# A change to a kernel

A Trainium2 kernel in Tile for eight cores. Each change is traced through the code before it is run; then its result is given, and at the end why.

## The inputs

From the reference program:

~~~python
kernel_name = 'mk_flamingo_gated_d1_seqx_r4_ed6da2'
~~~

The reference program's inputs, by name, type and shape, before any split over the cores:

~~~text
x: bfloat16 [8, 512, 512]
ctx_2048: bfloat16 [8, 1601, 512]
g_xattn: bfloat16 [1]
g_ffn: bfloat16 [1]
L0_xattn_wq: bfloat16 [512, 512]
L0_xattn_bq: bfloat16 [512]
L0_xattn_wkv: bfloat16 [1024, 512]
L0_xattn_bkv: bfloat16 [1024]
L0_xattn_wp: bfloat16 [512, 512]
L0_xattn_bp: bfloat16 [512]
L0_ffn_gate_w: bfloat16 [32, 512]
L0_ffn_gate_bias: bfloat16 [32]
L0_ffn_w1: bfloat16 [32, 512, 256]
L0_ffn_w2: bfloat16 [32, 256, 512]
L0_ffn_w3: bfloat16 [32, 512, 256]
L0_ffn_shared_gate: bfloat16 [512, 512]
L0_ffn_shared_up: bfloat16 [512, 512]
L0_ffn_shared_down: bfloat16 [512, 512]
~~~

## The kernel

This version passes the check below. Parts that the changes do not touch are left out, as marked.

~~~python
import numpy as np
import concourse.bass as bass
import concourse.tile as tile
from concourse import mybir
BF = mybir.dt.bfloat16
F16 = mybir.dt.float16
F32 = mybir.dt.float32
I32 = mybir.dt.int32
U32 = mybir.dt.uint32
ALU = mybir.AluOpType
ACTF = mybir.ActivationFunctionType
AX = mybir.AxisListType
PSUM = bass.MemoryType.PSUM
GROUPS = [list(range(8))]
MAGIC = 12582912.0
M = 1601
MT = 13
LAST = M - 12 * 128
NP = 6
LAG = 3
BG = 4
TW = 4
SHIFT = 10.0
ALLAX = ("core_a", "core_b", "hbm")
def input_shard_spec():
    return {
        "x": (ALLAX, None, None),
        "ctx_2048": (ALLAX, None, None),
        "L0_ffn_w1": (ALLAX, None, None),
        "L0_ffn_w2": (ALLAX, None, None),
        "L0_ffn_w3": (ALLAX, None, None),
    }
def mrows(i):
    return 128 if i < 12 else LAST
def kernel(tc, ins, outs):
    nc = tc.nc
    V, A, G, T, SY = nc.vector, nc.scalar, nc.gpsimd, nc.tensor, nc.sync
    out = outs[0]
    ms_cm = tc.manual_schedule(engines={mybir.EngineType.PE, mybir.EngineType.SP})
    ms_cm.__enter__()
    cst_cm = tc.tile_pool(name="cst", bufs=1)
    cst = cst_cm.__enter__()
    wk_cm = tc.tile_pool(name="wk", bufs=2)
    wk = wk_cm.__enter__()
    sm_cm = tc.tile_pool(name="sm", bufs=4)
    sm = sm_cm.__enter__()
    att_cm = tc.tile_pool(name="att", bufs=1)
    att = att_cm.__enter__()
    ap_cm = tc.tile_pool(name="ap", bufs=2, reuse_waits="tile")
    ap = ap_cm.__enter__()
    hd_cm = tc.tile_pool(name="hd", bufs=1)
    hd = hd_cm.__enter__()
    cin = ins["ctx_2048"][0, :, :]
    xs = cst.tile([128, 4, 512], BF, name="xs")
    xin = ins["x"].rearrange("b (t p) c -> p (b t) c", p=128)
    wq = hd.tile([128, 4, 512], BF, name="wq")
    wqin = ins["L0_xattn_wq"].rearrange("(t p) c -> p t c", p=128)
    wqT = att.tile([128, 4, 512], BF, name="wqT", tag="wqT")
    wq0 = att.tile([128, 4, 256], BF, name="wq0")
    wk0 = att.tile([128, 4, 256], BF, name="wk0")
    wkvT = att.tile([128, 4, 1024], BF, name="wkvT", tag="wkvT")
    ctxT = att.tile([128, 4, MT * 128], BF, name="ctxT", tag="ctxT")
    wkvin = ins["L0_xattn_wkv"]
    ctx = hd.tile([128, 4, 512], BF, name="ctx")
    wkv = hd.tile([128, 512], BF, name="wkv")
    SY.dma_start(out=xs[:, 0, :], in_=xin[:, 0, :])
    A.dma_start(out=wq[:, 0, :], in_=wqin[:, 0, :])
    SY.dma_start(out=wkv[:], in_=wkvin[0:128, :])
    SY.dma_start(out=ctx[:], in_=cin[0:512, :].rearrange("(t p) c -> p t c", p=128))
    SY.dma_start(out=xs[:, 1:4, :], in_=xin[:, 1:4, :])
    SY.dma_start(out=wq[:, 1:4, :], in_=wqin[:, 1:4, :])
    for k in range(4):
        SY.dma_start_transpose(out=wkvT[:, k, 128:1024], in_=wkvin[128:1024, k * 128:(k + 1) * 128])
    for k in range(4):
        SY.dma_start_transpose(out=ctxT[:, k, 512:1600], in_=cin[512:1600, k * 128:(k + 1) * 128])
    bqc = cst.tile([128, 4], BF, name="bqc")
    gg = cst.tile([128, 2], BF, name="gg")
    with nc.allow_non_contiguous_dma(reason="bias columns"):
        A.dma_start(out=bqc[:], in_=ins["L0_xattn_bq"][:].rearrange("(t p) -> p t", p=128))
    with nc.allow_non_contiguous_dma(reason="last row"):
        SY.dma_start(out=ctxT[:, :, 1600:1601], in_=cin[1600:1601, :].rearrange("o (k p) -> p k o", p=128))
    bvb = cst.tile([128, 512], BF, name="bvb")
    SY.dma_start(out=bvb[:], in_=ins["L0_xattn_bkv"][512:1024].unsqueeze(0).to_broadcast([128, 512]))
    SY.dma_start(out=gg[:, 0:1], in_=ins["g_xattn"][:].unsqueeze(0).to_broadcast([128, 1]))
    SY.dma_start(out=gg[:, 1:2], in_=ins["g_ffn"][:].unsqueeze(0).to_broadcast([128, 1]))
    bpb = cst.tile([128, 512], BF, name="bpb")
    SY.dma_start(out=bpb[:], in_=ins["L0_xattn_bp"][:].unsqueeze(0).to_broadcast([128, 512]))
    gbb = cst.tile([128, 32], BF, name="gbb")
    SY.dma_start(out=gbb[:], in_=ins["L0_ffn_gate_bias"][:].unsqueeze(0).to_broadcast([128, 32]))
    wp = hd.tile([128, 4, 512], BF, name="wp")
    SY.dma_start(out=wp[:], in_=ins["L0_xattn_wp"].rearrange("(t p) c -> p t c", p=128))
    gw = cst.tile([32, 512], BF, name="gw")
    SY.dma_start(out=gw[:], in_=ins["L0_ffn_gate_w"][:, :])
    nshift = cst.tile([128, 1], F32, name="nshift")
    V.memset(nshift[:], -SHIFT)
    warm = cst.tile([128, 1], F32, name="warm")
    A.activation(warm[:], nshift[:], ACTF.Exp)
    magic = cst.tile([128, 1], F32, name="magic")
    V.memset(magic[:], MAGIC)
    Di = cst.tile([128, 128], I32, name="Di")
    G.iota(Di[:], pattern=[[1, 128]], base=0, channel_multiplier=-1)
    mhalf = cst.tile([128, 1], F32, name="mhalf")
    G.memset(mhalf[:], -0.5)
    D = cst.tile([128, 128], BF, name="D")
    V.tensor_copy(D[:], Di[:])
    ident = cst.tile([128, 128], BF, name="ident")
    V.tensor_single_scalar(ident[:], D[:], 0.0, op=ALU.is_equal)
    ident32 = cst.tile([128, 128], F32, name="ident32")
    V.tensor_copy(ident32[:], ident[:])
    ones32 = cst.tile([128, 128], F32, name="ones32")
    G.memset(ones32[:], 1.0)
    tri = cst.tile([128, 128], BF, name="tri")
    ones = cst.tile([128, 128], BF, name="ones")
    it32i = cst.tile([128, 32], I32, name="it32i")
    G.iota(it32i[:], pattern=[[1, 32]], base=0, channel_multiplier=0)
    it32 = cst.tile([128, 32], F32, name="it32")
    pid = G.partition_id()
    rowi = cst.tile([128, 1], I32, name="rowi")
    G.iota(rowi[:], pattern=[[0, 1]], base=0, channel_multiplier=1)
    rowf = cst.tile([128, 1], F32, name="rowf")
    zt = cst.tile([128, 128], BF, name="zt")
    dup = cst.tile([128, 2, 2, 2, 32], F32, name="dup")
    for pp_ in range(2):
        V.tensor_copy(dup[:, pp_], ident32[:, 64 * pp_:64 * pp_ + 64].rearrange("x (a d) -> x a d", d=32).unsqueeze(2).to_broadcast([128, 2, 2, 32]))
    lowi = cst.tile([128, 1], I32, name="lowi")
    V.tensor_single_scalar(lowi[:], rowi[:], 32, op=ALU.bitwise_and)
    nlow = cst.tile([128, 1], F32, name="nlow")
    V.tensor_copy(nlow[:], lowi[:])
    V.tensor_single_scalar(nlow[:], nlow[:], -1.0 / 32.0, op=ALU.mult)
    sb2 = cst.tile([128, 8, 2], F32, name="sb2")
    ggf = cst.tile([128, 2], F32, name="ggf")
    tg = cst.tile([128, 2], F32, name="tg")
    tgfh = cst.tile([128, 1], F32, name="tgfh")
    hall = nc.dram_tensor("hall", [4, 8, 128, 512], BF)
    yall = nc.dram_tensor("yall", [4096 + 128, 512], BF)
    tabi = cst.tile([128, 8, 8], I32, name="tabi")
    G.iota(tabi[:], pattern=[[1, 8], [-1, 8]], base=0, channel_multiplier=0)
    tab = cst.tile([128, 8, 8], F32, name="tab")
    m8 = cst.tile([128, 8], F32, name="m8")
    rbi = cst.tile([128, 8, 4], I32, name="rbi")
    G.iota(rbi[:], pattern=[[128, 8], [1024, 4]], base=0, channel_multiplier=0)
    rbt = cst.tile([128, 32], F32, name="rbt")
    ohA = cst.tile([128, 4, 4, 32], F32, name="ohA")
    lpA = cst.tile([128, 4, 4], F32, name="lpA")
    wA = cst.tile([128, 4, 4], F32, name="wA")
    rbA = cst.tile([128, 4, 4], F32, name="rbA")
    flag = cst.tile([128, 1], I32, name="flag")
    nbad = cst.tile([128, 1], F32, name="nbad")
    rzA = cst.tile([128, 4, 4, 4], F32, name="rzA")
    srcf = cst.tile([128, 4], F32, name="srcf")
    it128 = cst.tile([128, 128], BF, name="it128")
    idacc = cst.tile([128, 64], BF, name="idacc")
    sgw = cst.tile([128, 32], F32, name="sgw")
    amq = cst.tile([128, 4, 4], F32, name="amq")
    pidf = cst.tile([128, 1], F32, name="pidf")
    def tg_prep():
        G.memset(ones[:], 1.0)
        G.memset(zt[:], 0.0)
        for k in range(4):
            SY.dma_start(out=yall[4096:4224, k * 128:(k + 1) * 128], in_=zt[:])
        G.tensor_single_scalar(tab[:], tabi[:], 0, op=ALU.is_gt)
        G.tensor_copy(m8[:], tab[:, bass.ds(pid, 1), :].rearrange("p o b -> p (o b)"))
        G.tensor_copy(rbt[:], rbi[:].rearrange("p a b -> p (a b)"))
        V.tensor_reduce(out=pidf[:], in_=m8[:], axis=AX.X, op=ALU.add)
        for t in range(4):
            G.tensor_single_scalar(srcf[:, t:t + 1], pidf[:], 8.0 * t, op=ALU.add)
        G.tensor_single_scalar(tri[:], D[:], 0.0, op=ALU.is_gt)
        G.tensor_copy(it32[:], it32i[:])
        G.tensor_copy(rowf[:], rowi[:])
        V.tensor_single_scalar(it128[:], D[:], rowf[:], op=ALU.add)
        G.tensor_copy(ggf[:], gg[:])
        A.activation(tg[:], ggf[:], ACTF.Tanh)
        G.tensor_single_scalar(tgfh[:], tg[:, 1:2], 0.5, op=ALU.mult)
    def run(*gens):
        gens = list(gens)
        while gens:
            for gn in list(gens):
                try:
                    next(gn)
                except StopIteration:
                    gens.remove(gn)
    def g_stats(src, tagp, res):
        st = sm.tile([128, 6], F32, name="st", tag="st" + tagp)
        V.bn_stats(st[:], src)
        yield
        mv = sm.tile([128, 2], F32, name="mv", tag="mv" + tagp)
        V.bn_aggr(mv[:], st[:])
        yield
        ve = sm.tile([128, 1], F32, name="ve", tag="ve" + tagp)
        V.tensor_single_scalar(ve[:], mv[:, 1:2], 1e-5, op=ALU.add)
        rstd = sm.tile([128, 1], F32, name="rstd", tag="rs" + tagp)
        G.tensor_tensor(out=rstd[:], in0=ve[:], in1=mhalf[:], op=ALU.pow)
        yield
        res["ln"] = (mv, rstd)
    def layer_stats(src, tagp):
        r = {}
        run(g_stats(src, tagp, r))
        return r["ln"]
    def round_clamp(src, inv, dst, eng):
        r1 = wk.tile([128, 512], F32, name="r1", tag="r1")
        if eng is A:
            A.activation(r1[:], src, ACTF.Identity, scale=inv, bias=magic[:])
        else:
            eng.tensor_scalar(out=r1[:], in0=src, scalar1=inv, scalar2=MAGIC, op0=ALU.mult, op1=ALU.add)
        for _ in range(1 if eng is V else 3):
            yield
        V.tensor_scalar(out=dst, in0=r1[:], scalar1=-MAGIC, scalar2=127.0, op0=ALU.add, op1=ALU.min)
        yield
    def diag_of(s):
        sdg = sm.tile([128, 128], F32, name="sdiag", tag="sdiag", bufs=4)
        V.tensor_single_scalar(sdg[:], ident32[:], s, op=ALU.mult)
        return sdg
    def g_quant(src, tagp, res):
        am = sm.tile([128, 1], F32, name="am", tag="am" + tagp)
        V.tensor_reduce(out=am[:], in_=src, axis=AX.X, op=ALU.max, apply_absolute_value=True)
        for _ in range(1):
            yield
        V.tensor_single_scalar(am[:], am[:], 127.0 * 1e-8, op=ALU.max)
        yield
        inv = sm.tile([128, 1], F32, name="inv", tag="inv" + tagp)
        V.reciprocal(inv[:], am[:])
        yield
        V.tensor_single_scalar(inv[:], inv[:], 127.0, op=ALU.mult)
        s = sm.tile([128, 1], F32, name="s", tag="s" + tagp)
        V.tensor_single_scalar(s[:], am[:], 1.0 / 127.0, op=ALU.mult)
        yield
        res["q"] = (s, inv)
    def quant_scale(src, tagp):
        r = {}
        run(g_quant(src, tagp, r))
        return r["q"]
    def weight_scale(wt, o0, o1, s, inv, tagp):
        n = o1 - o0
        am = sm.tile([128, n], F32, name="am", tag="wam" + tagp, bufs=1)
        for o in range(o0, o1):
            V.tensor_reduce(out=am[:, o - o0:o - o0 + 1], in_=wt[:, o, :], axis=AX.X, op=ALU.max, apply_absolute_value=True)
            yield
        sh = sm.tile([128, n], BF, name="wsh", tag="wsh" + tagp, bufs=1)
        lo = sm.tile([128, n], F32, name="wlo", tag="wlo" + tagp, bufs=1)
        r = sm.tile([128, n], F32, name="wr", tag="wr" + tagp, bufs=1)
        V.tensor_single_scalar(s, am[:], 1.0 / 127.0, op=ALU.mult)
        yield
        for it in range(2):
            V.tensor_copy(sh[:], s)
            yield
# ... lines 246 to 258 left out
        f = sm.tile([128, n], F32, name="wf", tag="wf" + tagp, bufs=1)
# ... lines 260 to 271 left out
    q2 = att.tile([128, 8, 512], F16, name="q2", tag="q2")
    KT2 = att.tile([128, 8, MT * 128], F16, name="KT2", tag="KT2")
    Va = att.tile([128, MT, 16, 33], F16, name="Va", tag="Va")
    xqT = att.tile([128, 4, 512], BF, name="xqT", tag="xqT")
    sxb = att.tile([128, 512], F32, name="sxb")
    wpT = cst.tile([128, 4, 512], BF, name="wpT")
    swp = cst.tile([128, 512], F32, name="swp")
    gwT = cst.tile([128, 4, 32], F32, name="gwT")
    swq = cst.tile([128, 4, 2], F32, name="swq")
    V.tensor_copy(swq[:, :, 1], bqc[:])
    invq = cst.tile([128, 4], F32, name="invq")
    swpc = cst.tile([128, 4], F32, name="swpc")
    invp = cst.tile([128, 4], F32, name="invp")
    osb = [None] * 4
    base = cst.tile([128, 4, 512], F32, name="base")
    selb = cst.tile([128, 4, 32], BF, name="selb")
    ps_cm = tc.tile_pool(name="ps", bufs=2, space=PSUM)
    ps = ps_cm.__enter__()
    pS_cm = tc.tile_pool(name="pS", bufs=2, space=PSUM)
    pS = pS_cm.__enter__()
    pA_cm = tc.tile_pool(name="pA", bufs=2, space=PSUM)
    pA = pA_cm.__enter__()
    def transpose4(src_fn, dst, rows=128, eng=None, clamp=False):
        pt = ps.tile([128, 4, 128], src_fn(0).dtype, name="pt", tag="m")
        for k in range(4):
            T.transpose(pt[:, k, :rows], src_fn(k), ident[:rows, :rows])
        if clamp:
            V.tensor_single_scalar(dst, pt[:, :, :rows], -127.0, op=ALU.max)
        elif eng is A:
            A.copy(dst, pt[:, :, :rows])
        else:
            V.tensor_copy(dst, pt[:, :, :rows])
    def bcast_row(sdg, dst, scalar=None):
        psx = ps.tile([128, 128], F32, name="psx", tag="m")
        T.matmul(psx[:], ones32[:], sdg[:], start=True, stop=True)
        if scalar is None:
            V.tensor_copy(dst, psx[:])
        else:
            V.tensor_single_scalar(dst, psx[:], scalar, op=ALU.mult)
    pre = {}
    def wq_pre(o0, o1, eng):
        yield from weight_scale(wq, o0, o1, swq[:, o0:o1, 0], invq[:, o0:o1], "q%d" % o0)
        for o in range(o0, o1):
            wqd = wk.tile([128, 512], BF, name="wqd", tag="wqd%d" % o, bufs=1)
            yield from round_clamp(wq[:, o, :], invq[:, o:o + 1], wqd[:], eng)
            pre["wq", o] = wqd
            yield
    def wq_prep(o):
# ... lines 320 to 322 left out
        pt = ps.tile([128, 4, 128], BF, name="pt", tag="m")
# ... lines 324 to 329 left out
        pd = ps.tile([128, 2, 2], F32, name="pd", tag="m")
# ... lines 331 to 333 left out
    def wp_pre():
        yield from weight_scale(wp, 0, 4, swpc[:], invp[:], "p")
        for o in range(4):
            wpd = wk.tile([128, 512], BF, name="wpd", tag="wpd%d" % o, bufs=1)
            yield from round_clamp(wp[:, o, :], invp[:, o:o + 1], wpd[:], G)
            pre["wp", o] = (wpd, diag_of(swpc[:, o:o + 1]))
            yield
    def wp_prep(o):
        bg_done("pwp")
        wpd, sdg = pre["wp", o]
        transpose4(lambda k: wpd[:, k * 128:(k + 1) * 128], wpT[:, :, o * 128:(o + 1) * 128], clamp=True)
        bcast_row(sdg, swp[:, o * 128:(o + 1) * 128], tg[:, 0:1])
    def x_pre(t, eng):
        r = {}
        yield from g_stats(xs[:, t, :], "x", r)
        mv, rstd = r["ln"]
        xn = wk.tile([128, 512], F32, name="xn", tag="xn")
        V.tensor_scalar(out=xn[:], in0=xs[:, t, :], scalar1=mv[:, 0:1], scalar2=rstd[:], op0=ALU.subtract, op1=ALU.mult)
        yield
        yield from g_quant(xn[:], "x", r)
        s, inv = r["q"]
        xq = wk.tile([128, 512], BF, name="xq", tag="xq", bufs=4)
        yield from round_clamp(xn[:], inv[:], xq[:], eng)
        pre["x", t] = (diag_of(s[:]), xq)
    def x_prep(t):
        if t:
            bg_done("px%d" % t)
        sdg, xq = pre["x", t]
        transpose4(lambda k: xq[:, k * 128:(k + 1) * 128], xqT[:, :, t * 128:(t + 1) * 128], clamp=True)
        bcast_row(sdg, sxb[:, t * 128:(t + 1) * 128])
    def dup_cols(dst, src):
        dv = dst.rearrange("p k (h r d) -> p k h r d", r=2, d=32)
        for r in range(2):
            V.tensor_copy(dv[:, :, :, r, :], src.rearrange("p k (h d) -> p k h d", d=32))
    def q_dup(pr, t0, t1):
        n = (t1 - t0) * 128
        pq = ps.tile([128, 512], F32, name="pq", tag="m")
        for k in range(4):
            T.matmul(pq[:, :n], wq0[:, k, pr * 128:(pr + 1) * 128], xqT[:, k, t0 * 128:t1 * 128], start=(k == 0), stop=(k == 3))
        qf = wk.tile([128, 512], F32, name="qf", tag="qf", bufs=1)
        V.scalar_tensor_tensor(out=qf[:, :n], in0=pq[:, :n], scalar=sb2[:, pr, 0:1], in1=sxb[:, t0 * 128:t1 * 128], op0=ALU.mult, op1=ALU.mult)
        qh = wk.tile([128, 512], F16, name="qh", tag="qh")
        V.tensor_single_scalar(qh[:, :n], qf[:, :n], sb2[:, pr, 1:2], op=ALU.add)
        V.scalar_tensor_tensor(out=qf[:, :n], in0=qh[:, :n], scalar=nlow[:], in1=qf[:, :n], op0=ALU.mult, op1=ALU.add)
        V.tensor_single_scalar(q2[:, pr, t0 * 128:t1 * 128], qf[:, :n], sb2[:, pr, 1:2], op=ALU.add)
    def q_proj(g, t0, t1):
        n = (t1 - t0) * 128
        pq = ps.tile([128, 512], F32, name="pq", tag="m")
        for k in range(4):
            T.matmul(pq[:, :n], wqT[:, k, g * 128:(g + 1) * 128], xqT[:, k, t0 * 128:t1 * 128], start=(k == 0), stop=(k == 3))
        qf = wk.tile([128, 512], F32, name="qf", tag="qf", bufs=1)
        V.scalar_tensor_tensor(out=qf[:, :n], in0=pq[:, :n], scalar=swq[:, g, 0:1], in1=sxb[:, t0 * 128:t1 * 128], op0=ALU.mult, op1=ALU.mult)
        qh = wk.tile([128, 2, 512], F16, name="qh", tag="qh2")
        V.tensor_single_scalar(qh[:, 0, :n], qf[:, :n], swq[:, g, 1:2], op=ALU.add)
        V.scalar_tensor_tensor(out=qh[:, 1, :n], in0=qf[:, :n], scalar=swq[:, g, 1:2], in1=qh[:, 0, :n], op0=ALU.add, op1=ALU.subtract)
        for h in range(4):
            for r in range(2):
                p0 = 64 * (h % 2) + 32 * r
                SY.dma_start(out=q2[p0:p0 + 32, 2 * g + h // 2, t0 * 128:t1 * 128], in_=qh[32 * h:32 * h + 32, r, :n])
    def k_dup(pr, c, eng=None):
        n = 512 if c < 3 else LAST
        pk = ps.tile([128, 512], F32, name="pk", tag="m")
        for k in range(4):
            T.matmul(pk[:, :n], wk0[:, k, pr * 128:(pr + 1) * 128], ctxT[:, k, c * 512:c * 512 + n], start=(k == 0), stop=(k == 3))
        (A.copy if eng is A else V.tensor_copy)(KT2[:, pr, c * 512:c * 512 + n], pk[:, :n])
    ktg = {}
    def k_proj(g, c):
        n = 512 if c < 3 else LAST
        if c == 0:
            ktg[g] = att.tile([128, MT * 128], F16, name="KTg", tag="KTg", bufs=1)
        pk = ps.tile([128, 512], F32, name="pk", tag="m")
# ... lines 405 to 407 left out
        if c == 3:
            for h in range(4):
                for r in range(2):
                    p0 = 64 * (h % 2) + 32 * r
                    SY.dma_start(out=KT2[p0:p0 + 32, 2 * g + h // 2, 0:M], in_=ktg[g][32 * h:32 * h + 32, 0:M])
    def v_proj(g, c):
        mts = list(range(c * 4, min(c * 4 + 4, MT)))
        r = 128 if c < 3 else LAST
        pv = ps.tile([128, 4, 128], F32, name="pv", tag="m")
        for j, i in enumerate(mts):
            for k in range(4):
                T.matmul(pv[:r, j, :], ctxT[:, k, i * 128:i * 128 + r], wkvT[:, k, 512 + g * 128:512 + (g + 1) * 128], start=(k == 0), stop=(k == 3))
        n = len(mts)
        (A.copy if g == 0 else V.tensor_copy)(Va[:r, c * 4:c * 4 + n, g * 4:g * 4 + 4, 0:32], pv[:r, 0:n, :].rearrange("p j (h d) -> p j h d", d=32))
    SCALE = 1.0 / float(np.sqrt(32.0))
    side = []
    done = set()
    def add(tag, fn, *args):
        side.append((tag, fn, args))
    def pop():
        if side:
            tag, fn, args = side.pop(0)
            fn(*args)
            done.add(tag)
    def need(*tags):
        for tag in tags:
            while tag not in done:
                assert side, tag
                pop()
    def base_prep():
        tbp = wk.tile([128, 512], F32, name="tbp", tag="xn")
        V.tensor_single_scalar(tbp[:], bpb[:], tg[:, 0:1], op=ALU.mult)
        for t in range(4):
            V.tensor_tensor(out=base[:, t, :], in0=xs[:, t, :], in1=tbp[:], op=ALU.add)
    mw = {}
    def gw_prep():
        transpose4(lambda k: gw[:, k * 128:(k + 1) * 128], gwT[:], rows=32)
        pw = ps.tile([128, 32], F32, name="pw", tag="m")
        for k in range(4):
            T.matmul(pw[:], ones32[:], gwT[:, k, :], start=(k == 0), stop=(k == 3))
        V.tensor_copy(sgw[:], pw[:])
    def expert_tiles():
        mw["w"] = (att.tile([128, 4, 4, 256], BF, name="w1", tag="wkvT"), mw["pool"].tile([128, 4, 2, 512], BF, name="w2", tag="w2"),
                   att.tile([128, 4, 4, 256], BF, name="w3", tag="ctxT"))
        w1, w2, w3 = mw["w"]
        for e in range(4):
            SY.dma_start(out=w1[:, e], in_=ins["L0_ffn_w1"][e].rearrange("(k p) f -> p k f", p=128))
            SY.dma_start(out=w3[:, e], in_=ins["L0_ffn_w3"][e].rearrange("(k p) f -> p k f", p=128))
            SY.dma_start(out=w2[:, e], in_=ins["L0_ffn_w2"][e].rearrange("(k p) f -> p k f", p=128))
    def expert_weights():
        hd_cm.__exit__(None, None, None)
        mw["cm"] = tc.tile_pool(name="mw", bufs=1)
        mw["pool"] = mw["cm"].__enter__()
        expert_tiles()
        sh["sd"] = mw["pool"].tile([128, 4, 512], BF, name="sd")
        SY.dma_start(out=sh["sd"][:], in_=ins["L0_ffn_shared_down"].rearrange("(t p) c -> p t c", p=128))
    def ffn_weights():
        sh["sg"] = att.tile([128, 4, 512], BF, name="sg", tag="xqT")
        sh["su"] = att.tile([128, 4, 512], BF, name="su", tag="wqT")
        for n in ("sg", "su"):
            SY.dma_start(out=sh[n][:], in_=ins["L0_ffn_shared_" + {"sg": "gate", "su": "up"}[n]].rearrange("(t p) c -> p t c", p=128))
    sh = {}
    def run_(fn, *a):
        run(fn(*a))
    pt = ps.tile([128, 4, 128], BF, name="pt", tag="m")
# ... lines 473 to 488 left out
    def bg(tag, gn):
        bgs.append([tag, gn])
# ... lines 491 to 503 left out
    def bg_done(tag):
        while tag not in done:
            assert bgs, tag
            bg_step(1)
    def chain(*items):
        for tag, gn in items:
            yield from gn
            done.add(tag)
    bg("A", chain(("px1", x_pre(1, G)), ("px3", x_pre(3, G))))
# ... lines 513 to 540 left out
    def qtag(g, qt):
        if g == 0:
            return "q01" if qt else None
        return "q%d0" % g
    units = []
# ... lines 546 to 552 left out
    def unit_S(u):
# ... lines 554 to 556 left out
        if g or c:
            need("kd%d" % g if g else "k0%d" % c)
        mts = list(range(c * 4, min(c * 4 + 4, MT)))
        r = 128 if c < 3 else LAST
        S = pS.tile([128, 2, 512], F32, name="S", tag="S")
        for j, mi in enumerate(mts):
# ... lines 563 to 566 left out
    def unit_exp(u):
        g, qt, c, pair = u
        n = (min(c * 4 + 4, MT) - c * 4) * 128
        r = 128 if c < 3 else LAST
        S = live[u]
        P = ap.tile([128, 2, 512], F16, name="P", tag="P", bufs=NP)
        A.activation(P[:r, :, :n], S[:r, :, :n], ACTF.Exp, scale=SCALE, bias=nshift[:r, :])
        live[u] = P
    def unit_AV(u):
        g, qt, c, pair = u
        need("v%d%d" % (g, c))
        mts = list(range(c * 4, min(c * 4 + 4, MT)))
        r = 128 if c < 3 else LAST
        if c == 0 and pair == 0:
            avs[(g, qt)] = pA.tile([128, 4, 33], F32, name="av", tag="av")
        av = avs[(g, qt)]
        P = live.pop(u)
# ... lines 584 to 588 left out
        if c == 3 and pair == 1:
            if osb[qt] is None:
                osb[qt] = ap.tile([128, 512], F32, name="osb", tag="osb%d" % qt, bufs=1)
# ... lines 592 to 598 left out
    def tail(t):
        z = zs.setdefault(t, {})
        yield from g_quant(amq[:, t, :], "o", z)
        s, inv = z["q"]
        z["s"] = s
        oq = ap.tile([128, 512], BF, name="oq", tag="oq", bufs=1)
        yield from round_clamp(osb[t][:], inv[:], oq[:], V)
        z["oq"] = oq
        for _ in range(TW):
            yield
        oq = z["oq"]
        z["oqT"] = ap.tile([128, 4, 128], BF, name="oqT", tag="oqT", bufs=1)
        transpose4(lambda k: oq[:, k * 128:(k + 1) * 128], z["oqT"][:], clamp=True)
        yield
        for _ in range(TW):
            yield
        po = ps.tile([128, 512], F32, name="po", tag="m")
        for k in range(4):
            T.matmul(po[:], z["oqT"][:, k, :], wpT[:, k, :], start=(k == 0), stop=(k == 3))
        xt = wk.tile([128, 512], F32, name="xt", tag="xn")
# ... lines 619 to 624 left out
        for _ in range(TW - 2):
            yield
        ph = ps.tile([128, 4, 128], F32, name="ph", tag="m")
        for k in range(4):
            T.transpose(ph[:, k, :], x1[:, k * 128:(k + 1) * 128], ident32[:])
        hT32 = ap.tile([128, 4, 128], F32, name="hT32", tag="hT32", bufs=1)
        st = sm.tile([128, 6], F32, name="st", tag="sth")
# ... lines 632 to 635 left out
        mv = sm.tile([128, 2], F32, name="mv", tag="mvh")
        V.bn_aggr(mv[:], st[:])
        yield
        ve = sm.tile([128, 1], F32, name="ve", tag="veh")
        V.tensor_single_scalar(ve[:], mv[:, 1:2], 1e-5, op=ALU.add)
        rstd = sm.tile([128, 1], F32, name="rstd", tag="rsh")
        G.tensor_tensor(out=rstd[:], in0=ve[:], in1=mhalf[:], op=ALU.pow)
        nm = sm.tile([128, 1], F32, name="nmh", tag="nmh")
        V.tensor_single_scalar(nm[:], mv[:, 0:1], -1.0, op=ALU.mult)
        for _ in range(TW - 1):
            yield
        pg = ps.tile([128, 32], F32, name="pg", tag="m")
        for k in range(4):
            T.matmul(pg[:], hT32[:, k, :], gwT[:, k, :], start=(k == 0), stop=(k == 3))
        hr = sm.tile([128, 1], F32, name="hr", tag="hrh")
        V.tensor_single_scalar(hr[:], rstd[:], 0.5, op=ALU.mult)
        yield
        sc = sm.tile([128, 32], F32, name="sc", tag="sc")
# ... lines 654 to 656 left out
        hb = z.get("hb") or ap.tile([128, 512], BF, name="hb", tag="hb%d" % t, bufs=1)
# ... lines 658 to 664 left out
        scb = sm.tile([128, 32], F32, name="scb", tag="scb")
        V.tensor_tensor(out=scb[:], in0=sc[:], in1=gbb[:], op=ALU.add)
        yield
        srt = sm.tile([128, 4, 8], F32, name="srt", tag="srt")
        for gi in range(4):
            V.max(out=srt[:, gi, :], in_=scb[:, gi * 8:(gi + 1) * 8])
        gs = sm.tile([128, 8], F32, name="gs", tag="gs")
# ... lines 672 to 675 left out
        gsr = sm.tile([128, 8], F32, name="gsr", tag="gsr")
        V.max(out=gsr[:], in_=gs[:])
        yield
        gix = sm.tile([128, 8], U32, name="gix", tag="gix")
        V.max_index(out=gix[:], in_max=gsr[:], in_values=gs[:])
        yield
        gixf = sm.tile([128, 2], F32, name="gixf", tag="gixf")
        V.tensor_copy(gixf[:], gix[:, 0:2])
        yield
        gm = sm.tile([128, 2, 4], F32, name="gm", tag="gm")
        V.tensor_tensor(out=gm[:], in0=it32[:, 0:4].unsqueeze(1).to_broadcast([128, 2, 4]), in1=gixf[:].unsqueeze(2).to_broadcast([128, 2, 4]), op=ALU.is_equal)
        yield
        gmask = sm.tile([128, 4], F32, name="gmask", tag="gmask")
        V.tensor_tensor(out=gmask[:], in0=gm[:, 0, :], in1=gm[:, 1, :], op=ALU.add)
        yield
        tmp = sm.tile([128, 32], F32, name="tmp", tag="tmp")
        V.tensor_tensor(out=tmp[:].rearrange("p (g e) -> p g e", e=8), in0=scb[:].rearrange("p (g e) -> p g e", e=8), in1=gmask[:].unsqueeze(2).to_broadcast([128, 4, 8]), op=ALU.mult)
        yield
        tv = sm.tile([128, 8], F32, name="tv", tag="tv")
        V.max(out=tv[:], in_=tmp[:])
        yield
        tix = sm.tile([128, 8], U32, name="tix", tag="tix")
        V.max_index(out=tix[:], in_max=tv[:], in_values=tmp[:])
        yield
        tixf = sm.tile([128, 4], F32, name="tixf", tag="tixf")
# ... lines 701 to 707 left out
        rk = sm.tile([128, 4, 32, 2], BF, name="rk", tag="rk", bufs=1)
# ... lines 709 to 712 left out
        for _ in range(TW):
            yield
        oh, sc = z["oh"], z["sc"]
        pp = ps.tile([128, 32], F32, name="pp", tag="m")
        for u in range(t + 1):
            T.matmul(pp[:], tri[:] if u == t else ones[:], selb[:, u, :], start=(u == 0), stop=(u == t))
        pk = sm.tile([128, 4, 32], F32, name="pk2", tag="pk2", bufs=1)
        V.tensor_tensor(out=pk[:], in0=oh, in1=pp[:].unsqueeze(1).to_broadcast([128, 4, 32]), op=ALU.mult)
# ... lines 721 to 724 left out
        OHp = ap.tile([128, 4, 128], BF, name="OHp", tag="h32", bufs=1)
        V.tensor_tensor(out=OHp[:], in0=it128[:].unsqueeze(1).to_broadcast([128, 4, 128]), in1=lp.unsqueeze(2).to_broadcast([128, 4, 128]), op=ALU.is_equal)
        yield
        pi = ps.tile([128, 64], F32, name="pi", tag="m")
        for k in range(4):
            T.matmul(pi[:], OHp[:, k, :], rk[:, k].rearrange("p e c -> p (e c)"), start=(k == 0), stop=(k == 3))
        if t == 0:
            V.tensor_copy(idacc[:], pi[:])
        else:
            V.tensor_tensor(out=idacc[:], in0=pi[:], in1=idacc[:], op=ALU.add)
        yield
        hT = z.get("hT") or ap.tile([128, 4, 128], BF, name="hT", tag="hT%d" % t, bufs=1)
# ... lines 737 to 739 left out
        ww = sm.tile([128, 4, 32], F32, name="ww", tag="ww", bufs=1)
# ... lines 741 to 745 left out
        wsum = sm.tile([128, 1], F32, name="wsum", tag="wsum")
# ... lines 747 to 756 left out
        rbk = sm.tile([128, 4, 32], F32, name="rbk", tag="ww", bufs=1)
# ... lines 758 to 761 left out
    def safe_attention():
        idh = ap.tile([128, 128], F16, name="idh", tag="P", bufs=NP)
        V.tensor_copy(idh[:], ident[:])
        for qt in range(4):
            osb[qt] = ap.tile([128, 512], F32, name="osb", tag="osb%d" % qt, bufs=1)
            for h in range(16):
                p0, pr, g = 64 * (h % 2), h // 2, h // 4
                qh = q2[p0:p0 + 64, pr, qt * 128:(qt + 1) * 128]
                mx = sm.tile([128, 4], F32, name="mx", tag="mx")
                for c in range(4):
                    n = 512 if c < 3 else LAST
                    S = pM.tile([128, 512], F32, name="S1", tag="s", bufs=2)
                    T.matmul(S[:, :n], qh, KT2[p0:p0 + 64, pr, c * 512:c * 512 + n], start=True, stop=True)
                    V.tensor_reduce(out=mx[:, c:c + 1], in_=S[:, :n], axis=AX.X, op=ALU.max)
                nm = sm.tile([128, 1], F32, name="nm", tag="nm")
                V.tensor_reduce(out=nm[:], in_=mx[:], axis=AX.X, op=ALU.max)
                V.tensor_single_scalar(nm[:], nm[:], -SCALE, op=ALU.mult)
                av = pM.tile([128, 33], F32, name="av1", tag="pob")
                for c in range(4):
                    n = 512 if c < 3 else LAST
                    S = pM.tile([128, 512], F32, name="S2", tag="s", bufs=2)
                    T.matmul(S[:, :n], qh, KT2[p0:p0 + 64, pr, c * 512:c * 512 + n], start=True, stop=True)
                    P = ap.tile([128, 512], F16, name="P1", tag="P", bufs=NP)
                    A.activation(P[:, :n], S[:, :n], ACTF.Exp, scale=SCALE, bias=nm[:])
                    pt = ps.tile([128, 4, 128], F16, name="pt1", tag="m")
                    mts = list(range(c * 4, min(c * 4 + 4, MT)))
                    r = 128 if c < 3 else LAST
                    for j, mi in enumerate(mts):
                        T.transpose(pt[:r, j, :], P[:, j * 128:j * 128 + r], idh[:])
                    PT = ap.tile([128, 4, 128], F16, name="PT", tag="P", bufs=NP)
                    V.tensor_copy(PT[:r, :len(mts), :], pt[:r, :len(mts), :])
                    for j, mi in enumerate(mts):
                        T.matmul(av[:], PT[:r, j, :], Va[:r, mi, h, :], start=(mi == 0), stop=(mi == MT - 1))
                rs = sm.tile([128, 1], F32, name="rsz", tag="rsz")
# ... lines 796 to 799 left out
    def check_rows():
        okf = sm.tile([128, 64], F32, name="okf", tag="okf", bufs=1)
        rv = rzA[:].rearrange("p a b c -> p (a b c)")
        V.tensor_single_scalar(okf[:], rv, 1e-9, op=ALU.is_ge)
        V.scalar_tensor_tensor(out=okf[:], in0=rv, scalar=2000.0, in1=okf[:], op0=ALU.is_le, op1=ALU.mult)
        okm = sm.tile([128, 1], F32, name="okm", tag="okm", bufs=1)
        V.tensor_reduce(out=okm[:], in_=okf[:], axis=AX.X, op=ALU.min)
        V.tensor_scalar(out=okm[:], in0=okm[:], scalar1=-1.0, scalar2=1.0, op0=ALU.mult, op1=ALU.add)
        pf = pM.tile([128, 1], F32, name="pf", tag="c")
        T.matmul(pf[:], ones32[:], okm[:], start=True, stop=True)
        V.tensor_copy(nbad[:], pf[:])
    def shared(t):
        z = zs[t]
        p1 = pM.tile([128, 4, 128], F32, name="p1", tag="s", bufs=2)
# ... lines 814 to 816 left out
        p2 = pM.tile([128, 4, 128], F32, name="p2", tag="s", bufs=2)
# ... lines 818 to 820 left out
        th = wk.tile([128, 4, 128], F32, name="th", tag="qh2")
# ... lines 822 to 825 left out
        gt = ap.tile([128, 4, 128], BF, name="gt", tag="gt")
        V.tensor_tensor(out=gt[:], in0=p2[:], in1=th[:], op=ALU.mult)
        yield
        p3 = pM.tile([128, 512], F32, name="p3", tag="s", bufs=2)
# ... lines 830 to 833 left out
    NU = len(units)
    def after_AV(u):
        g, qt, c, pair = u
        if (g, c, pair) == (3, 3, 1) and qt < 3:
            need("mw")
            bg("tail%d" % qt, tail(qt))
# ... lines 840 to 861 left out
    pM_cm = tc.tile_pool(name="pM", bufs=1, space=PSUM)
    pM = pM_cm.__enter__()
    kept = {}
    def keep(name, shape, dt):
        if name not in kept:
            kept[name] = cst.tile(shape, dt, name=name)
        return kept[name]
    def seq(*gens):
        for gn in gens:
            yield from gn
    def finish(redo):
        if redo:
# ... lines 874 to 877 left out
                run(tail(t))
            ffn_weights()
            expert_tiles()
        w1, w2, w3 = mw["w"]
        filler = seq(*[shared(t) for t in range(4)])
        def fill(n=1):
            for _ in range(n):
                next(filler, None)
        cnt = keep("cnt", [128, 33], F32)
        own = keep("own", [128, 8, 4], F32)
        call = keep("call", [128, 8, 33], F32)
        idv = keep("idv", [128, 8, 4, 2], BF)
        with tc.collective(replica_groups=GROUPS, shared_outs=[hall[t] for t in range(4)] + [own[:], call[:], idv[:]], sems=7) as cc:
            for t in range(3):
                cc.remote_dma_broadcast_einops(hall[t], zs[t]["hb"][:], remote_sem=cc.sems[t], repeat="R p f -> S R p f")
            for i, _ in enumerate(tail(3)):
                if i == 6 and not redo:
                    check_rows()
            pc = pM.tile([128, 32], F32, name="pc", tag="c")
            for u in range(4):
                T.matmul(pc[:], ones[:], selb[:, u, :], start=(u == 0), stop=(u == 3))
            V.tensor_copy(cnt[:, 0:32], pc[:])
            V.tensor_copy(cnt[:, 32:33], nbad[:])
            cc.remote_dma_broadcast_einops(own[:], cnt[:, 0:32].rearrange("p (a b) -> p a b", b=4), remote_sem=cc.sems[4], rearrange="R p S f -> S p R f")
            cc.remote_dma_broadcast_einops(idv[:].rearrange("p s i c -> p s (i c)"), idacc[:].rearrange("p (s f) -> p s f", s=8), remote_sem=cc.sems[5], rearrange="R p S f -> S p R f")
            cc.remote_dma_broadcast_einops(call[:], cnt[:], remote_sem=cc.sems[6], repeat="R p f -> S p R f")
            cc.remote_dma_broadcast_einops(hall[3], zs[3]["hb"][:], remote_sem=cc.sems[3], repeat="R p f -> S R p f")
            for t in range(3):
                cc.wait_inc(cc.sems[t], 16, acquire=[hall[t]])
            cc.wait_inc(cc.sems[4], 16, acquire=[own[:]])
            cc.wait_inc(cc.sems[5], 16, acquire=[idv[:]])
            cc.wait_inc(cc.sems[3], 16, acquire=[hall[3]])
            cc.wait_inc(cc.sems[6], 16, acquire=[call[:]])
        ms2 = tc.manual_schedule(engines={mybir.EngineType.PE, mybir.EngineType.SP, mybir.EngineType.Pool, mybir.EngineType.DVE})
        ms2.__enter__()
        fill(3)
        sums = [keep("sum%d" % j, [128, 12, 4], F32) for j in range(3)]
        for j in range(3):
            V.memset(sums[j][:, 0:4, :], 0.0)
        for j in range(3):
            sh_ = 1 << j
            src = sums[j - 1] if j else None
            if j == 0:
                V.tensor_copy(sums[0][:, 4:5, :], own[:, 0:1, :])
                V.tensor_tensor(out=sums[0][:, 5:12, :], in0=own[:, 1:8, :], in1=own[:, 0:7, :], op=ALU.add)
            else:
                V.tensor_tensor(out=sums[j][:, 4:12, :], in0=src[:, 4:12, :], in1=src[:, 4 - sh_:12 - sh_, :], op=ALU.add)
        bs = sums[2][:, 3:11, :]
        pm = pM.tile([128, 4, 2], F32, name="pm", tag="c")
        obs = [ap.tile([128, 512], BF, name="ob%d" % i, tag="osb%d" % i, bufs=1) for i in range(4)]
        hflat = hall[:, :, :, :].rearrange("t b p f -> (t b p) f")
        Xa = att.tile([128, 3, 512], BF, name="Xa", tag="KTg")
        Xb = att.tile([128, 512], BF, name="Xb", tag="sxb")
        X = [Xa[:, 0, :], Xa[:, 1, :], Xa[:, 2, :], Xb[:, :]]
        S8 = [None] * 4
        for i in range(5):
            if i < 4:
                S8[i] = ap.tile([128, 8, 128], BF, name="S8", tag="P", bufs=NP)
                V.tensor_tensor(out=S8[i][:], in0=D[:].unsqueeze(1).to_broadcast([128, 8, 128]), in1=bs[:, :, i:i + 1].to_broadcast([128, 8, 128]), op=ALU.is_equal)
                for b in range(8):
                    T.matmul(pm[:, i, :], S8[i][:, b, :], idv[:, b, i, :], start=(b == 0), stop=(b == 7), skip_group_check=True)
            if i == 1:
                fill(1)
            if i:
                mt = sm.tile([128, 2], F32, name="mt", tag="mt")
                V.tensor_copy(mt[:], pm[:, i - 1, :])
                tki = sm.tile([128, 1], I32, name="tki", tag="tki")
                V.scalar_tensor_tensor(out=tki[:], in0=mt[:, 0:1], scalar=128.0, in1=mt[:, 1:2], op0=ALU.mult, op1=ALU.add)
                G.indirect_dma_start(out=X[i - 1], out_offset=None, in_=hflat, in_offset=bass.IndirectOffsetOnAxis(ap=tki[:, 0:1], axis=0),
                                     bounds_check=4095, oob_is_err=False)
        def expert(i):
            xe = ap.tile([128, 4, 128], BF, name="xe", tag="P", bufs=NP)
            transpose4(lambda k: X[i][:, k * 128:(k + 1) * 128], xe[:])
            yield
            ph = pM.tile([128, 4, 128], F32, name="ph", tag="ph", bufs=2)
            for f in range(2):
                for k in range(4):
                    T.matmul(ph[:, f, :], w1[:, i, k, f * 128:(f + 1) * 128], xe[:, k, :], start=(k == 0), stop=(k == 3))
            for f in range(2):
                for k in range(4):
                    T.matmul(ph[:, 2 + f, :], w3[:, i, k, f * 128:(f + 1) * 128], xe[:, k, :], start=(k == 0), stop=(k == 3))
            eth = ap.tile([128, 2, 128], F32, name="eth", tag="P", bufs=NP)
            A.activation(eth[:], ph[:, 0:2, :], ACTF.Tanh, scale=0.5)
            esl = ap.tile([128, 2, 128], F32, name="esl", tag="P", bufs=NP)
            V.scalar_tensor_tensor(out=esl[:], in0=eth[:], scalar=1.0, in1=ph[:, 0:2, :], op0=ALU.add, op1=ALU.mult)
            eg = ap.tile([128, 2, 128], BF, name="eg", tag=["oq", "oqT"][i % 2], bufs=1)
            V.scalar_tensor_tensor(out=eg[:], in0=esl[:], scalar=0.5, in1=ph[:, 2:4, :], op0=ALU.mult, op1=ALU.mult)
            yield
            pob = pM.tile([128, 512], F32, name="pob", tag="pob")
            for f in range(2):
                T.matmul(pob[:], eg[:, f, :], w2[:, i, f, :], start=(f == 0), stop=(f == 1))
            A.copy(obs[i][:], pob[:])
            yield
        ex = [expert(i) for i in range(4)]
        yv = yall[0:4096, :].rearrange("(i s p) f -> i s p f", i=4, s=8)
        with tc.collective(replica_groups=GROUPS, shared_outs=[yv[i] for i in range(4)], sems=4) as cc:
            for n, i in enumerate((0, 0, 1, 1, 0, 2, 2, 1, 3, 3, 2, 3)):
                next(ex[i])
                if n in (4, 7, 10, 11):
                    cc.remote_dma_broadcast_einops(yv[i], obs[i][:], remote_sem=cc.sems[i], repeat="R p f -> S R p f")
            for i in range(4):
                cc.wait_inc(cc.sems[i], 16, acquire=[yv[i]])
        Bo = keep("Bo", [128, 32], F32)
        cm8 = ap.tile([128, 8, 32], F32, name="cm8", tag="h32", bufs=1)
        V.tensor_tensor(out=cm8[:], in0=call[:, :, 0:32], in1=m8[:].unsqueeze(2).to_broadcast([128, 8, 32]), op=ALU.mult)
        V.tensor_reduce(out=Bo[:], in_=cm8[:].rearrange("p b e -> p e b"), axis=AX.X, op=ALU.add)
        pB = ap.tile([128, 16, 32], F32, name="pB", tag="hT32", bufs=1)
        V.tensor_tensor(out=pB[:], in0=ohA[:].rearrange("p t k e -> p (t k) e"), in1=Bo[:].unsqueeze(1).to_broadcast([128, 16, 32]), op=ALU.mult)
        pos = keep("pos", [128, 16], F32)
        V.tensor_reduce(out=pos[:], in_=pB[:], axis=AX.X, op=ALU.add)
        V.tensor_tensor(out=pos[:], in0=pos[:], in1=lpA[:].rearrange("p t k -> p (t k)"), op=ALU.add)
        drop = keep("drop", [128, 16], F32)
        V.tensor_scalar(out=drop[:], in0=pos[:], scalar1=127.5, scalar2=4096.0, op0=ALU.is_gt, op1=ALU.mult)
        V.scalar_tensor_tensor(out=pos[:], in0=pos[:], scalar=127.0, in1=rbA[:].rearrange("p t k -> p (t k)"), op0=ALU.min, op1=ALU.add)
        yix = keep("yix", [128, 16], I32)
        V.tensor_tensor(out=yix[:], in0=drop[:], in1=pos[:], op=ALU.max)
        fin = [ap.tile([128, 512], BF, name="fin%d" % t, tag="hT%d" % t, bufs=1) for t in range(4)]
        gat = {}
        def gather(t):
            for k in range(4):
                if k % 2 == 0:
                    gat[t, k // 2] = ap.tile([128, 2, 512], BF, name="gat", tag="P", bufs=NP)
                G.indirect_dma_start(out=gat[t, k // 2][:, k % 2, :], out_offset=None, in_=yall[:, :], in_offset=bass.IndirectOffsetOnAxis(ap=yix[:, 4 * t + k:4 * t + k + 1], axis=0),
                                     bounds_check=4223, oob_is_err=False)
        def combine(t):
            for k in range(4):
                V.scalar_tensor_tensor(out=base[:, t, :] if k < 3 else fin[t][:], in0=gat[t, k // 2][:, k % 2, :], scalar=wA[:, t, k:k + 1], in1=base[:, t, :], op0=ALU.mult, op1=ALU.add)
        ov = out.rearrange("r (t p) h -> t p r h", p=128)
        fall = [att.tile([128, 8, 512], BF, name="fall0", tag="ctxT"), att.tile([128, 8, 512], BF, name="fall1", tag="wkvT"), mw["pool"].tile([128, 8, 512], BF, name="fall2", tag="w2"),
                att.tile([128, 8, 256], BF, name="fall3", tag="xqT"), att.tile([128, 8, 256], BF, name="fall4", tag="wqT")]
        gather(0)
        gather(1)
        fill(8)
        with tc.collective(replica_groups=GROUPS, shared_outs=[f[:] for f in fall], sems=5) as cc:
            for t in range(4):
                combine(t)
                if t == 0:
                    fill(4)
                for j, src in ([(t, fin[t][:])] if t < 3 else [(3, fin[3][:, 0:256]), (4, fin[3][:, 256:512])]):
                    cc.remote_dma_broadcast_einops(fall[j][:], src, remote_sem=cc.sems[j], repeat="R p f -> S p R f")
                if t < 2:
                    gather(t + 2)
            for j in range(5):
                cc.wait_inc(cc.sems[j], 16, acquire=[fall[j][:]])
        for t in range(3):
            SY.dma_start(out=ov[t], in_=fall[t][:])
        for j in range(2):
            SY.dma_start(out=ov[3][:, :, j * 256:(j + 1) * 256], in_=fall[3 + j][:])
        ms2.__exit__(None, None, None)
    finish(False)
    sm_f = sm.tile([128, 1], F32, name="smf", tag="smf", bufs=1)
    V.tensor_reduce(out=sm_f[:], in_=kept["call"][:, :, 32], axis=AX.X, op=ALU.add)
    V.tensor_copy(flag[:], sm_f[:])
    rbad = nc.values_load(flag[0:1, 0:1], min_val=0, max_val=1024)
    with tc.If(rbad > 0):
        finish(True)
    ms_cm.__exit__(None, None, None)
    for cm in (pM_cm, ps_cm, mw["cm"], ap_cm, att_cm, sm_cm, wk_cm, cst_cm):
        cm.__exit__(None, None, None)
~~~

## The check

Each version is built for the chip and then run in the instruction-level simulator with its race detector on. The run must end, and the outputs must be finite and agree with the reference within bounds. A version can fail by a data race, a semaphore race, a deadlock, NaN or inf, wrong values, a read of memory that it has not written, or a refusal by the build. The simulator fills memory that was never written with NaN and refuses most reads of bytes that still belong to an earlier tile. Tile gives a tile its slot at its first write; tiles of one tag take their slots in the order in which the code first writes them, while other ready work may be reordered; a deadlock over slots is found when the kernel is built.

## Change 1, to the kernel above

~~~diff
--- before.py
+++ after.py
@@ -2,6 +2,7 @@
 import concourse.bass as bass
 import concourse.tile as tile
 from concourse import mybir
+from concourse.replica_groups import get_cc_xor_peer_info
 BF = mybir.dt.bfloat16
 F16 = mybir.dt.float16
 F32 = mybir.dt.float32
@@ -1002,23 +1003,29 @@
         def combine(t):
             for k in range(4):
                 V.scalar_tensor_tensor(out=base[:, t, :] if k < 3 else fin[t][:], in0=gat[t, k // 2][:, k % 2, :], scalar=wA[:, t, k:k + 1], in1=base[:, t, :], op0=ALU.mult, op1=ALU.add)
+        def to_rank0(cc, sem, parts):
+            for arm in tc.SwitchCoreId([mybir.EngineType.Pool]):
+                me = arm.logical % 8
+                peer = get_cc_xor_peer_info(arm.logical, me, node_id_4=arm.node_id_4)
+                for dst, src in parts:
+                    cc.remote_dma(dst[:, me, :], src, remote_sem=sem, pid=peer.peer_pid, routing_id=peer.peer_routing_id, dma_engine_mask=peer.peer_dma_mask)
+                if me == 0:
+                    n = sum(bin(get_cc_xor_peer_info(arm.logical + r, r, node_id_4=arm.node_id_4).peer_dma_mask).count("1") for r in range(8))
+                    cc.wait_inc(sem, n * len(parts), acquire=[dst[:] for dst, _ in parts])
         ov = out.rearrange("r (t p) h -> t p r h", p=128)
         fall = [att.tile([128, 8, 512], BF, name="fall0", tag="ctxT"), att.tile([128, 8, 512], BF, name="fall1", tag="wkvT"), mw["pool"].tile([128, 8, 512], BF, name="fall2", tag="w2"),
                 att.tile([128, 8, 256], BF, name="fall3", tag="xqT"), att.tile([128, 8, 256], BF, name="fall4", tag="wqT")]
         gather(0)
         gather(1)
         fill(8)
-        with tc.collective(replica_groups=GROUPS, shared_outs=[f[:] for f in fall], sems=5) as cc:
+        with tc.collective(replica_groups=GROUPS, shared_outs=[f[:] for f in fall], sems=4) as cc:
             for t in range(4):
                 combine(t)
                 if t == 0:
                     fill(4)
-                for j, src in ([(t, fin[t][:])] if t < 3 else [(3, fin[3][:, 0:256]), (4, fin[3][:, 256:512])]):
-                    cc.remote_dma_broadcast_einops(fall[j][:], src, remote_sem=cc.sems[j], repeat="R p f -> S p R f")
+                to_rank0(cc, cc.sems[t], [(fall[t], fin[t][:])] if t < 3 else [(fall[3], fin[3][:, 0:256]), (fall[4], fin[3][:, 256:512])])
                 if t < 2:
                     gather(t + 2)
-            for j in range(5):
-                cc.wait_inc(cc.sems[j], 16, acquire=[fall[j][:]])
         for t in range(3):
             SY.dma_start(out=ov[t], in_=fall[t][:])
         for j in range(2):
~~~

### Trace

1. The diff, in order.
   - Import: adds `get_cc_xor_peer_info`. No memory is touched.
   - `to_rank0`: a new helper with a `SwitchCoreId` on Pool. Each arm issues `cc.remote_dma(dst[:, me, :], src, ...)`. A `wait_inc` stands only under `if me == 0`.
   - Collective: `sems=5` becomes `sems=4`, while `shared_outs` still names all five `fall` tiles.
   - Loop body: the broadcast of `fin[t]` into `fall[j]` becomes a `to_rank0` call on `cc.sems[t]`, with two parts for t = 3.
   - Removed: the five waits `cc.wait_inc(cc.sems[j], 16, acquire=[fall[j][:]])`, which every core executed.
   - Not changed: the stores `SY.dma_start(out=ov[t], in_=fall[t][:])` and the two half-width stores into `ov[3]`.

2. Destination of the sends. `me = arm.logical % 8` and the peer is asked for with the XOR distance `me`. For me = 0 this gives 0^0 = 0, for me = 3 it gives 3^3 = 0, and for me = 7 it gives 7^7 = 0. Every core therefore addresses rank 0 of its group, in keeping with the helper's name. Row `me` of `dst` is distinct for each sender, so eight writes of `[128, 512]` fill `[128, 8, 512]` on rank 0 with no overlap.

3. Shapes. For t = 0..2, `dst[:, me, :]` is `[128, 512]` BF and `fin[t][:]` is `[128, 512]` BF. For t = 3, the two destinations are `[128, 256]` and the sources are `fin[3][:, 0:256]` and `fin[3][:, 256:512]`. These agree, and both ends are in SBUF.

4. Semaphore counts on rank 0. Is the wait value consistent with the increments? In the arm with me = 0, `arm.logical + r` runs over the eight members and XOR distance r brings each back to rank 0. The sum of mask bit counts is thus taken over the same peer information that the eight senders use. If each mask has b_r bits, the threshold is the sum of b_r for one part and twice that for t = 3, where two transfers per sender increment one semaphore. Each t has its own semaphore, 0..3, so `sems=4` suffices. The Trainium skill's DMA page says each participating engine posts its own increment, and that only the full count means that all data landed. Waiting for the complete sum fits that rule, assuming the builder's remote increment is one per mask bit, as the helper counts it. A partial count cannot satisfy the wait, since the threshold is the total of all increments for that t.

5. Deadlock. Rank 0's Pool waits inside the t = 0 call before it reaches `gather(2)`. Do the other cores need anything from rank 0 before their t = 0 send? That send needs `combine(0)`, which needs `gather(0)` from the local `yall`, already complete after the previous collective's waits. Cores 1..7 have no `wait_inc` in their arms and go on through t = 1, 2, 3. Rank 0 itself sends before it waits. The t = 3 wait on rank 0 likewise depends only on other cores' sends, which do not depend on rank 0. No cycle appears.

6. Source lifetime. `fin[t]` uses tag `hT%d` with one slot. `combine(t)` writes it once at k = 3, and the send reads it through Tile's dependency tracking. Nothing writes `fin[t]` again before the redo branch, so no overwrite shows.

7. Who writes `fall` on each core before the stores? On rank 0, all eight rows of each tile are filled by the remote transfers and acquired by the wait. On cores 1..7, the trace is:
   - `combine(0)` writes `base` and `fin[0]`, both local.
   - `to_rank0` issues a transfer whose destination is on rank 0, not this core.
   - The arm has no `wait_inc` because `me` is not 0.
   - No other printed line writes `fall[0]`.

   Before the change, each core received eight rows through the broadcast with `repeat="R p f -> S p R f"`. Now cores 1..7 receive none: 0 of 8 rows, for each of the five tiles.

8. Does a guard keep cores 1..7 away from `fall`? The stores read:
   - `for t in range(3): SY.dma_start(out=ov[t], in_=fall[t][:])`
   - `SY.dma_start(out=ov[3][:, :, j * 256:(j + 1) * 256], in_=fall[3 + j][:])`

   They stand outside `SwitchCoreId`, and no `If` on the core surrounds them. Every core executes them, core 5 as well as core 0, and each reads the full tile.

9. What lies in those bytes on core 5? `fall[0]` has tag `ctxT`, whose slot last belonged to `w3`, written by the `L0_ffn_w3` loads. `fall[1]` has tag `wkvT`, last `w1`. `fall[2]` has tag `w2`, last the down weights. `fall[3]` and `fall[4]` have tags `xqT` and `wqT`, last `sg` and `su`. On core 5 the store of `fall[0]` reads 8 x 512 x 2 = 8192 bytes per partition, exactly the 4 x 4 x 256 x 2 = 8192 bytes of `w3`. These bytes were written, but by an earlier tile.

10. Does naming `fall` in `shared_outs` count as a write? It marks tiles that peers may write, and it may give the tile its slot, but it moves no bytes. The check refuses most reads of bytes that still belong to an earlier tile. If that refusal were absent on cores 1..7, their `out` would hold expert weights, which only a comparison limited to rank 0 would forgive. The printed code does not show such a limit.

11. The lines left out of `shared` could write only its own tiles; `fall` is created after them inside `finish`, so they cannot fill it.

12. Weighing. The addressing, shapes, counts and progress on rank 0 hold. The fault is on cores 1..7, on every schedule: the stores read five tiles that nothing on those cores has written, in slots last held by weights. A refused read at `SY.dma_start(out=ov[0], in_=fall[0][:])` is the first failure to expect, with wrong values on those cores behind it. What remains in doubt is whether the cores other than rank 0 are held to this at all.

Verdict before the run: it reads memory that it has not written, or goes out of bounds (chance of passing: 27 in 100).

### Result

The version read memory that it had not written, or went out of bounds.

~~~text
concourse.bass_interp.WorkerFailure: Worker process crashed during simulation: 2 (exit code 1), 3 (exit code 1), 4 (exit code 1), 5 (exit code 1), 6 (exit code 1), 7 (exit code 1), 8 (exit code 1)
Worker 2 raised RuntimeError: Attempt to read data for sbuf tensor fall0_4098 (id: 507) accessed memory that's potentially conflicting with
- w3_1909 (line 452, id: 228)
(The other workers' errors are in this exception's `raised`, and on stderr.)
~~~

## Trying a fix

Steps 7 to 9 of the trace found this fault. Workers 2 to 8 crash and worker 1 is not listed; worker 2 reads `fall0_4098` over `w3_1909`, both on tag `ctxT`. A repair can confine both store loops to rank 0, the only core whose `fall` tiles the new sends fill.

~~~diff
--- before.py
+++ after.py
@@ -1027,8 +1027,10 @@
                 if t < 2:
                     gather(t + 2)
-        for t in range(3):
-            SY.dma_start(out=ov[t], in_=fall[t][:])
-        for j in range(2):
-            SY.dma_start(out=ov[3][:, :, j * 256:(j + 1) * 256], in_=fall[3 + j][:])
+        for arm in tc.SwitchCoreId([mybir.EngineType.Pool]):
+            if arm.logical % 8 == 0:
+                for t in range(3):
+                    G.dma_start(out=ov[t], in_=fall[t][:])
+                for j in range(2):
+                    G.dma_start(out=ov[3][:, :, j * 256:(j + 1) * 256], in_=fall[3 + j][:])
         ms2.__exit__(None, None, None)
     finish(False)
~~~

Cores 1 to 7 no longer read any `fall` tile, and on rank 0 each store follows the join and waits for the announced count. The stores move to Pool, the engine on which the existing switch already builds. New risks are the empty arms and DMAs present in only some of the arms. The larger doubt is the one of step 12: `out` stays unwritten on cores 1 to 7, and a comparison there would fail. Chance of passing: 62 in 100.

The patched version passed the check.

The run confirms that with both store loops under `arm.logical % 8 == 0` the unwritten reads are gone, and that `out` on the other cores may stay unfilled; the patched version was not run on a chip. The patch cures the fault and keeps the sends to rank 0. It gives up the stores from SP: they are now issued from Pool. The empty arms did no harm in this run. No other printed place needs the same mending.

## Why change 1 failed

The deciding rule, that bytes which still belong to an earlier tile may as a rule not be read, comes from the check. Before the change, `repeat="R p f -> S p R f"` pushed all eight rows to every core, and each core's later store waited for its acquired count. On a chip, cores 1 to 7 would by the code copy leftover weights into `out` (not run); the passing version shows that their `out` need not be filled.

The trace in hindsight. Steps 7 to 9 decided it: no writer on cores 1 to 7, no guard around the stores, and `w3` in the `ctxT` slot. Step 5 is false where it takes `cc.wait_inc` for the wait in "Rank 0's Pool waits inside the t = 0 call before it reaches `gather(2)`". By default `cc.wait_inc` executes nothing and holds no engine; later accesses of the acquired buffers wait for the count. For the same reason step 1's "which every core executed" is false of the five removed waits, which were only declared. Step 5's clause that the other cores' sends "do not depend on rank 0" is also too wide, since a collective's peers wait for its ready signals. Its finding of no cycle stands. Step 4 assumed one remote increment per mask bit; the patched version keeps that count and passes. The doubt of steps 10 and 12, whether the other cores are held to this, is settled: their reads are refused, though their output may stay unwritten. Step 11 gives a wrong reason: `fill(8)` and `fill(4)`, which advance `shared`, are called after `fall` is created, and that the left-out lines write only its own tiles is not shown. Its conclusion stands, since `fall` is local to `finish` and `shared` is defined outside it.

To carry over. When a broadcast is narrowed to sends to one core, check every later read of the destination on the cores that no longer receive: each needs a writer there or a guard on the core id.
